# Threshold bit search in the penalty selection: the candidate carried directly, with two fewer dependent steps per bit

A Trainium2 kernel in raw Bass, reviewed for correctness before it was run.

## The reference

~~~python
import numpy as np
import jax
import jax.numpy as jnp
def _softmax(x, axis=-1):
    return jax.nn.softmax(x, axis=axis)
def _gelu(x):
    return jax.nn.gelu(x, approximate=True)
def _silu(x):
    return jax.nn.silu(x)
def _sigmoid(x):
    return jax.nn.sigmoid(x)
def _layernorm(x, axis=-1, eps=1e-05):
    m = jnp.mean(x, axis=axis, keepdims=True)
    v = jnp.var(x, axis=axis, keepdims=True)
    return (x - m) / jnp.sqrt(v + eps)
def _scatter_add(tgt, idx, src, axis=0):
    return tgt.at[idx].add(src)
def _segment_sum(src, seg, n):
    return jax.ops.segment_sum(src, seg, n)
kernel_name = 'mk_prb_d2_jaxref_r4_b96cab'
def setup_inputs(seed: int=0):
    np.random.seed(seed)
    _w = jnp.asarray
    def _L0_attn_setup():
        import jax, jax.numpy as jnp
        import numpy as np
        N_HEAD = 16
        MIN_CTX = 64
        FULL_CTX = 256
        def _pruning_ratio(T):
            if T < MIN_CTX:
                return 1.0
            if T >= FULL_CTX:
                return 0.2
            progress = (T - MIN_CTX) / (FULL_CTX - MIN_CTX)
            return 0.5 - 0.3 * progress
        key = jax.random.key(seed)
        ks = jax.random.split(key, 3)
        B, T, C = (2, 512, 256)
        x = jax.random.normal(ks[0], (B, T, C), jnp.float32)
        w_attn = jax.random.normal(ks[1], (3 * C, C), jnp.float32) * 0.02
        b_attn = jnp.zeros((3 * C,), jnp.float32)
        w_proj = jax.random.normal(ks[2], (C, C), jnp.float32) * 0.02
        b_proj = jnp.zeros((C,), jnp.float32)
        return {'x': x, 'w_attn': w_attn, 'b_attn': b_attn, 'w_proj': w_proj, 'b_proj': b_proj}
    _L0_attn_in = _L0_attn_setup()
    def _L0_ffn_setup():
        import jax, jax.numpy as jnp
        import numpy as np
        E, D, F, GATE_DIM = (8, 256, 1024, 16)
        B, T = (2, 512)
        key = jax.random.key(seed)
        ks = jax.random.split(key, 7)
        s = 0.02
        return {'hidden_states': jax.random.normal(ks[0], (B, T, D), dtype=jnp.float32), 'w_red': jax.random.normal(ks[1], (D, GATE_DIM), dtype=jnp.float32) * s, 'wg': jax.random.normal(ks[2], (E, GATE_DIM), dtype=jnp.float32), 'w1': jax.random.normal(ks[3], (E, D, F), dtype=jnp.float32) * s, 'b1': jax.random.normal(ks[4], (E, F), dtype=jnp.float32) * s, 'w2': jax.random.normal(ks[5], (E, F, D), dtype=jnp.float32) * s, 'b2': jax.random.normal(ks[6], (E, D), dtype=jnp.float32) * s}
    _L0_ffn_in = _L0_ffn_setup()
    def _L1_attn_setup():
        import jax, jax.numpy as jnp
        import numpy as np
        DIM = 256
        HEADS = 8
        DIM_QK = 64
        MAX_POS = 10
        SCALE = DIM_QK ** (-0.5)
        key = jax.random.key(seed)
        ks = jax.random.split(key, 6)
        b, n = (4, 512)
        x = jax.random.normal(ks[0], (b, n, DIM), dtype=jnp.float32)
        mask = jnp.ones((b, n), dtype=bool)
        s = DIM ** (-0.5)
        W_qk = jax.random.normal(ks[1], (DIM, DIM_QK * HEADS * 2), dtype=jnp.float32) * s
        W_v = jax.random.normal(ks[2], (DIM, DIM), dtype=jnp.float32) * s
        W_out = jax.random.normal(ks[3], (DIM, DIM), dtype=jnp.float32) * s
        b_out = jnp.zeros((DIM,), dtype=jnp.float32)
        conv = jax.random.normal(ks[4], (HEADS, 2 * MAX_POS + 1), dtype=jnp.float32) * 0.02
        return {'x': x, 'mask': mask, 'W_qk': W_qk, 'W_v': W_v, 'W_out': W_out, 'b_out': b_out, 'conv': conv}
    _L1_attn_in = _L1_attn_setup()
    def _L1_ffn_setup():
        import jax, jax.numpy as jnp
        import numpy as np
        D_MODEL, D_FF, RANK = (256, 1024, 64)
        B, S = (4, 1024)
        key = jax.random.key(seed)
        ks = jax.random.split(key, 7)
        return {'x': jax.random.normal(ks[0], (B, S, D_MODEL), dtype=jnp.float32), 'U1': jax.random.normal(ks[1], (D_MODEL, RANK), dtype=jnp.float32) * 0.02, 'V1': jax.random.normal(ks[2], (RANK, D_FF), dtype=jnp.float32) * 0.02, 'b1': jnp.zeros((D_FF,), dtype=jnp.float32), 'U2': jax.random.normal(ks[3], (D_FF, RANK), dtype=jnp.float32) * 0.02, 'V2': jax.random.normal(ks[4], (RANK, D_MODEL), dtype=jnp.float32) * 0.02, 'b2': jnp.zeros((D_MODEL,), dtype=jnp.float32)}
    _L1_ffn_in = _L1_ffn_setup()
    _d = {'L0_attn_x': _L0_attn_in['x'], 'L0_attn_w_attn': _L0_attn_in['w_attn'], 'L0_attn_b_attn': _L0_attn_in['b_attn'], 'L0_attn_w_proj': _L0_attn_in['w_proj'], 'L0_attn_b_proj': _L0_attn_in['b_proj'], 'L0_ffn_w_red': _L0_ffn_in['w_red'], 'L0_ffn_wg': _L0_ffn_in['wg'], 'L0_ffn_w1': _L0_ffn_in['w1'], 'L0_ffn_b1': _L0_ffn_in['b1'], 'L0_ffn_w2': _L0_ffn_in['w2'], 'L0_ffn_b2': _L0_ffn_in['b2'], 'L1_attn_mask': _L1_attn_in['mask'], 'L1_attn_W_qk': _L1_attn_in['W_qk'], 'L1_attn_W_v': _L1_attn_in['W_v'], 'L1_attn_W_out': _L1_attn_in['W_out'], 'L1_attn_b_out': _L1_attn_in['b_out'], 'L1_attn_conv': _L1_attn_in['conv'], 'L1_ffn_U1': _L1_ffn_in['U1'], 'L1_ffn_V1': _L1_ffn_in['V1'], 'L1_ffn_b1': _L1_ffn_in['b1'], 'L1_ffn_U2': _L1_ffn_in['U2'], 'L1_ffn_V2': _L1_ffn_in['V2'], 'L1_ffn_b2': _L1_ffn_in['b2']}
    _x0 = _d['L0_attn_x']
    _d['L0_attn_x'] = jax.random.normal(jax.random.fold_in(jax.random.key(seed), 1), (2, 2048, 256), dtype=_x0.dtype)
    del _x0
    return _d
def reference(L0_attn_x, L0_attn_w_attn, L0_attn_b_attn, L0_attn_w_proj, L0_attn_b_proj, L0_ffn_w_red, L0_ffn_wg, L0_ffn_w1, L0_ffn_b1, L0_ffn_w2, L0_ffn_b2, L1_attn_mask, L1_attn_W_qk, L1_attn_W_v, L1_attn_W_out, L1_attn_b_out, L1_attn_conv, L1_ffn_U1, L1_ffn_V1, L1_ffn_b1, L1_ffn_U2, L1_ffn_V2, L1_ffn_b2):
    def _L0_attn_ref(x, w_attn, b_attn, w_proj, b_proj):
        import jax, jax.numpy as jnp
        import numpy as np
        N_HEAD = 16
        MIN_CTX = 64
        FULL_CTX = 256
        def _pruning_ratio(T):
            if T < MIN_CTX:
                return 1.0
            if T >= FULL_CTX:
                return 0.2
            progress = (T - MIN_CTX) / (FULL_CTX - MIN_CTX)
            return 0.5 - 0.3 * progress
        B, T, C = x.shape
        nh = N_HEAD
        hd = C // nh
        neg_inf = jnp.float32(-jnp.inf)
        qkv = x @ w_attn.T + b_attn
        q, k, v = jnp.split(qkv, 3, axis=2)
        to_heads = lambda t: t.reshape(B, T, nh, hd).transpose(0, 2, 1, 3)
        q, k, v = (to_heads(q), to_heads(k), to_heads(v))
        att = jnp.einsum('bhid,bhjd->bhij', q, k) / jnp.sqrt(jnp.float32(hd))
        i = jnp.arange(T)
        causal = i[None, :] <= i[:, None]
        att = jnp.where(causal[None, None], att, neg_inf)
        S = jax.nn.relu(att[:, 0])
        S = S.at[..., 0].set(0.0)
        S = S * (1.0 - jnp.eye(T, dtype=S.dtype))
        S_shifted = jnp.concatenate([jnp.zeros((B, 1, T), S.dtype), S[:, :-1]], axis=1)
        FF = jnp.cumsum(S_shifted, axis=1)
        att = att - FF[:, None]
        ratio = _pruning_ratio(T)
        memory_budget = max(1, int(T * ratio))
        if ratio < 1.0:
            FF_mod = jnp.where(causal[None], FF, jnp.inf)
            sorted_idx = jnp.argsort(FF_mod, axis=-1)
            rank = jnp.argsort(sorted_idx, axis=-1)
            eff_k = jnp.minimum(memory_budget - 1, i + 1)
            keep = rank < eff_k[None, :, None]
            keep = keep | jnp.eye(T, dtype=bool)[None]
            att = jnp.where(keep[:, None], att, neg_inf)
        y = jax.nn.softmax(att, axis=-1) @ v
        y = y.transpose(0, 2, 1, 3).reshape(B, T, C)
        return y @ w_proj.T + b_proj
    def _L0_ffn_ref(hidden_states, w_red, wg, w1, b1, w2, b2):
        import jax, jax.numpy as jnp
        import numpy as np
        E, D, F, GATE_DIM = (8, 256, 1024, 16)
        B, T = (2, 512)
        b, t, c = hidden_states.shape
        x = hidden_states.reshape(-1, c)
        red = x @ w_red
        wg_n = wg / jnp.maximum(jnp.linalg.norm(wg, axis=1, keepdims=True), 0.0001)
        logits = red @ wg_n.T
        gates = jax.nn.softmax(logits, axis=1)
        idx = jnp.argmax(gates, axis=1)
        scores = jnp.take_along_axis(gates, idx[:, None], axis=1)
        h = jax.nn.gelu(jnp.einsum('td,edf->etf', x, w1) + b1[:, None, :], approximate=False)
        y = jnp.einsum('etf,efd->etd', h, w2) + b2[:, None, :]
        out = jnp.take_along_axis(y, idx[None, :, None], axis=0)[0]
        out = out * scores
        return out.reshape(b, t, c)
    def _L1_attn_ref(x, mask, W_qk, W_v, W_out, b_out, conv):
        import jax, jax.numpy as jnp
        import numpy as np
        DIM = 256
        HEADS = 8
        DIM_QK = 64
        MAX_POS = 10
        SCALE = DIM_QK ** (-0.5)
        b, n, _ = x.shape
        h, dqk = (HEADS, DIM_QK)
        dv = DIM // h
        qk = x @ W_qk
        q, k = jnp.split(qk, 2, axis=-1)
        v = x @ W_v
        q = q.reshape(b, n, h, dqk).transpose(0, 2, 1, 3)
        k = k.reshape(b, n, h, dqk).transpose(0, 2, 1, 3)
        v = v.reshape(b, n, h, dv).transpose(0, 2, 1, 3)
        dots = jnp.einsum('bhid,bhjd->bhij', q, k) * SCALE
        seq = jnp.arange(n)
        dist = jnp.clip(seq[None, :] - seq[:, None], -MAX_POS, MAX_POS) + MAX_POS
        bias = conv[:, dist]
        attn = jax.nn.softmax(dots + bias[None], axis=-1)
        out = jnp.einsum('bhij,bhjd->bhid', attn, v)
        out = out.transpose(0, 2, 1, 3).reshape(b, n, h * dv)
        return out @ W_out + b_out
    def _L1_ffn_ref(x, U1, V1, b1, U2, V2, b2):
        import jax, jax.numpy as jnp
        import numpy as np
        D_MODEL, D_FF, RANK = (256, 1024, 64)
        B, S = (4, 1024)
        P = jnp.einsum('bsd,dr->bsr', x, U1)
        H = jax.nn.gelu(jnp.einsum('bsr,rf->bsf', P, V1) + b1)
        Q = jnp.einsum('bsf,fr->bsr', H, U2)
        return jnp.einsum('bsr,rd->bsd', Q, V2) + b2
    x = L0_attn_x
    xn = _layernorm(x, axis=-1)
    x = x + _L0_attn_ref(xn, L0_attn_w_attn, L0_attn_b_attn, L0_attn_w_proj, L0_attn_b_proj) + _L0_ffn_ref(xn, L0_ffn_w_red, L0_ffn_wg, L0_ffn_w1, L0_ffn_b1, L0_ffn_w2, L0_ffn_b2)
    xn = _layernorm(x, axis=-1)
    x = x + _L1_attn_ref(xn, L1_attn_mask, L1_attn_W_qk, L1_attn_W_v, L1_attn_W_out, L1_attn_b_out, L1_attn_conv) + _L1_ffn_ref(xn, L1_ffn_U1, L1_ffn_V1, L1_ffn_b1, L1_ffn_U2, L1_ffn_V2, L1_ffn_b2)
    return x
_drawn_inputs = setup_inputs
def setup_inputs(seed=0):
    import zlib
    import numpy as np
    out = dict(_drawn_inputs(seed))
    spreads = {'L0_attn_b_attn': (0.0, 0.1),
     'L0_attn_b_proj': (0.0, 0.1),
     'L1_attn_b_out': (0.0, 2.0),
     'L1_ffn_b1': (0.0, 0.8),
     'L1_ffn_b2': (0.0, 2.0)}
    factors = {'L0_attn_w_attn': 3.175,
     'L0_ffn_w_red': 2.864,
     'L0_ffn_wg': 2.852,
     'L0_ffn_w1': 2.807,
     'L0_ffn_b1': 8.0,
     'L0_ffn_w2': 2.722,
     'L0_ffn_b2': 8.0,
     'L1_attn_conv': 64.0,
     'L1_ffn_U1': 8.0,
     'L1_ffn_V1': 8.0,
     'L1_ffn_U2': 8.0,
     'L1_ffn_V2': 8.0,
     'L1_attn_W_qk': 8.0,
     'L1_attn_W_v': 5.926,
     'L1_attn_W_out': 6.277}
    for name, (base, spread) in spreads.items():
        noise = np.random.default_rng([zlib.crc32(name.encode()), seed]).standard_normal(out[name].shape)
        drawn = base * np.exp(spread * noise) if base else spread * noise
        out[name] = jnp.asarray(drawn.astype(out[name].dtype))
    for name, factor in factors.items():
        out[name] = (out[name] * factor).astype(out[name].dtype)
    return out
~~~

## The kernel before

This version passed the check below.

Parts that the change does not touch are left out, as marked.

~~~python
from contextlib import ExitStack
import concourse.bass as bass
from concourse import mybir
F32 = mybir.dt.float32
BF16 = mybir.dt.bfloat16
I32 = mybir.dt.int32
I16 = mybir.dt.int16
U16 = mybir.dt.uint16
U32 = mybir.dt.uint32
ALU = mybir.AluOpType
ACT = mybir.ActivationFunctionType
AX = mybir.AxisListType
P = 128
CHUNK = 512
EPS = 1e-5
BIG = 1e30
def hold(engine, c):
    engine.sem_inc(c.passed, 1)
def build_constants(nc, c):
    with nc.semaphore("const_filled") as filled, nc.semaphore("const_made") as made, nc.Block() as block:
        @block.gpsimd
        def _(pool):
# ... lines 23 to 32 left out
def layernorm_transpose(nc, c, layer, X, XT, XN=None):
    with ExitStack() as ctx:
        sb = lambda n, s, d=F32: ctx.enter_context(nc.sbuf_tensor(f"{layer}_{n}", s, d))
# ... lines 36 to 44 left out
        xt_ps = ctx.enter_context(nc.psum_tensor(f"{layer}_ln_xt_ps", [P, 2, 2, CHUNK], F32))
# ... lines 46 to 51 left out
        def _(dve):
            dve.memset(eps[:], EPS).then_inc(eps_set, 1)
            with dve.Fori(0, 4) as it:
                for u in range(2):
# ... lines 56 to 67 left out
                    dve.scalar_tensor_tensor(newton[:, u, :], meanvar[:, u, :, 1], EPS, rstd[:, u, :],
                                             ALU.add, ALU.mult).then_inc(rstd_done, 1)
                    dve.wait_ge(rstd_done, g * 5 + 2)
                    dve.tensor_tensor(newton[:, u, :], newton[:, u, :], rstd[:, u, :], ALU.mult).then_inc(rstd_done, 1)
                    dve.wait_ge(rstd_done, g * 5 + 3)
                    dve.tensor_scalar(newton[:, u, :], newton[:, u, :], -0.5, 1.5, ALU.mult, ALU.add).then_inc(rstd_done, 1)
                    dve.wait_ge(rstd_done, g * 5 + 4)
                    dve.tensor_tensor(rstd[:, u, :], newton[:, u, :], rstd[:, u, :], ALU.mult).then_inc(rstd_done, 1)
                    dve.wait_ge(rstd_done, g * 5 + 5)
                    dve.wait_ge(xt_ready, g + 1)
# ... lines 78 to 132 left out
def project_qkv0(nc, c, XT, w_attn, b_attn, QS0, KS0, V0):
    NH, HD = 16, 16
    C = NH * HD
    SCALE = HD ** -0.5
    with ExitStack() as ctx:
        sb = lambda n, s, d=F32: ctx.enter_context(nc.sbuf_tensor(n, s, d))
# ... lines 139 to 150 left out
        proj_ps = ctx.enter_context(nc.psum_tensor("p0_proj", [P, 4, CHUNK], F32))
        v_ps = ctx.enter_context(nc.psum_tensor("p0_v_ps", [P, 4, CHUNK], F32))
# ... lines 153 to 160 left out
        def _(sp):
# ... lines 162 to 165 left out
            with sp.Fori(0, 4) as it:
                for u in range(2):
                    ch = it * 2 + u
                    b, t0 = ch // 4, (ch % 4) * CHUNK
                    for m in range(4):
                        sp.wait_ge(steps, ch * 16 + m * 4 + 4 + 1)
                        dst = QS0 if m < 2 else KS0
                        order = (high, high, high, mid, mid, low) if m < 2 else (high, mid, low, high, mid, high)
                        for term, part in enumerate(order):
                            sp.dma_start(dst[bass.ds(b * NH + 8 * (m % 2), 8), term * HD:(term + 1) * HD, bass.ds(t0, CHUNK)],
                                           part[:, m, :]).then_inc(split_stored[m], 16)
                    sp.wait_ge(v_copied, ch * 4 + 4 + 1)
# ... lines 178 to 255 left out
def experts_and_penalties(nc, c, XT, X, XN, XS, YS, w_red, wg, w1, b1, w2, b2, QS0, KS0, FFQ, FFK):
    NB, T, NH, HD = 2, 2048, 16, 16
    ROWS = 6 * HD
    BUDGET = int(T * 0.2) - 1
# ... lines 260 to 262 left out
    NE, F, GD, D = 8, 1024, 16, 256
    NT = 32
    SLOTS = 256
    BESIDE = (1, 3, 4, 4)
    TB = sum(BESIDE)
    first = lambda q4: sum(BESIDE[:q4])
    assert NB * TB >= NT * P // SLOTS + NE - 1
    NTILE = NB * TB + 2
    MOST = NT * P // SLOTS
    NF = F // P
    with ExitStack() as ctx:
        sb = lambda n, s, d=F32: ctx.enter_context(nc.sbuf_tensor(n, s, d))
        sem = c.sem
        ps = lambda n, s: ctx.enter_context(nc.psum_tensor(n, s, F32))
# ... lines 277 to 300 left out
        row_index = sb("e_row_index", [P, NTILE], U32)
        expert_index = sb("e_expert_index", [P, NTILE], U32)
        row_now = sb("e_row_now", [P, 2], U32)
        expert_now = sb("e_expert_now", [P, 2], U32)
        zeros = sb("e_zeros", [P, D])
        w1_sb = sb("e_w1", [P, 2, 2, F])
        w2_sb = sb("e_w2", [P, 2, NF, D])
        b1_sb = sb("e_b1", [P, 2, NF])
        b2_sb = sb("e_b2", [P, 2, D])
        xt = w1_sb[:, :, :, 0:CHUNK]
        xs = sb("e_xs", [P, 2, 2, D])
        xsT = sb("e_xsT", [P, 2, 2, SLOTS])
        hid = sb("e_hid", [P, 2, SLOTS])
        y_sb = sb("e_y_sb", [P, 2, 2, D])
        q0 = sb("s_q0", [ROWS, CHUNK], BF16)
        k0 = sb("s_k0", [ROWS, T], BF16)
        S = sb("s_S", [P, 2, T])
        carry = sb("s_carry", [P, T])
        FF = sb("s_FF", [P, 4, T])
        FFT = sb("s_FFT", [P, T // P, CHUNK])
        upper = sb("s_upper", [P, 4, T], I16)
        thr = sb("s_thr", [P, 4])
        upper_thr = sb("s_upper_thr", [P, 4])
        thr_bits = sb("s_thr_bits", [P, 4], I32)
        lower_bits = sb("s_lower_bits", [P, 4], I32)
        cand = sb("s_cand", [P, 4])
        bit = sb("s_bit", [P, 4])
        below = sb("s_below", [P, 4])
        take = sb("s_take", [P, 4])
        need = sb("s_need", [P, 4])
        less, equal = (FFT[:, 2 * i:2 * i + 2, :].rearrange("p j q -> p (j q)").bitcast(BF16) for i in range(2))
        h_ps = ps("e_h_ps", [P, 2, CHUNK])
        y_ps = ps("e_y_ps", [P, 4, CHUNK])
        small_loaded, norm, redT_ready, redT_done, logit_ready, logit_done = (
            sem("small_loaded"), sem("norm"), sem("redT_ready"), sem("redT_done"), sem("logit_ready"), sem("logit_done"))
        pick, place, rank_ready, counted = sem("pick"), sem("place"), sem("rank_ready"), sem("counted")
        xt_loaded = [sem(f"xt_loaded{u}") for u in range(2)]
        zeroed, cleared, rows_loaded, sorted_rows = sem("zeroed"), sem("cleared"), sem("rows_loaded"), sem("sorted_rows")
        index_set = sem("index_set")
        xs_loaded = [sem(f"xs_loaded{u}") for u in range(2)]
        w_loaded = [sem(f"w_loaded{u}") for u in range(2)]
        ys_stored = [sem(f"ys_stored{u}") for u in range(2)]
        xsT_ready, xsT_done = sem("xsT_ready"), sem("xsT_done")
        h_ready, h_done, y_ready, y_done = sem("h_ready"), sem("h_done"), sem("y_ready"), sem("y_done")
        order_set, exp_done = sem("order_set"), sem("exp_done")
        gathered = [sem(f"gathered{u}") for u in range(4)]
        head0_loaded, s_raw, s_pos, s_masked = sem("head0_loaded"), sem("s_raw"), sem("s_pos"), sem("s_masked")
        sums_ready, ff_done, ff_masked, chain = sem("sums_ready"), sem("ff_done"), sem("ff_masked"), sem("chain")
        kept, ff_final, fft_ready, fft_done = sem("kept"), sem("ff_final"), sem("fft_ready"), sem("fft_done")
        ff_stored, fft_stored, ff_free = sem("ff_stored"), sem("fft_stored"), sem("ff_free")
        NBIT, LOW, HALF = 31, 16, float(1 << 15)
        first_tile = lambda q4: 3 if q4 == 0 else 0
        block_steps = lambda q4: 4 + NBIT * (8 - first_tile(q4)) + 1 + 4 + 11 * (4 - first_tile(q4))
        sel_steps = lambda b, q4: b * sum(map(block_steps, range(4))) + sum(map(block_steps, range(q4)))
        with nc.Block() as block:
            @block.sync
            def _(sp):
                sp.dma_start(w_red_sb[:], w_red.rearrange("(h p) r -> p h r", p=P)).then_inc(small_loaded, 16)
                sp.dma_start(wg_sb[:], wg).then_inc(small_loaded, 16)
                sp.wait_ge(zeroed, 1)
                sp.dma_start(XS.rearrange("(p n) d -> p n d", p=P), zeros[:].rearrange("p (a d) -> p a d", a=1).broadcast_to([P, NB * TB * SLOTS // P, D])).then_inc(cleared, 16)
                sp.dma_start(FFT[:], XN.rearrange("p (j n) d -> p j (n d)", n=2)).then_inc(rows_loaded, 16)
                with sp.Fori(0, 4) as it:
                    for u in range(2):
                        ch = it * 2 + u
                        sp.wait_ge(redT_ready, ch + 1)
                        sp.dma_start(xt[:, u, :, :], XT[bass.ds(ch, 1), :, :, :].rearrange("a p h t -> (a p) h t")).then_inc(xt_loaded[u], 16)
            @block.gpsimd
            def _(pool):
                pool.iota(order[:], pattern=[[1, NE]], base=-NE, channel_multiplier=0,
                          allow_small_or_imprecise_dtypes=True).then_inc(order_set, 1)
                pool.memset(zeros[:], 0.0).then_inc(zeroed, 1)
                pool.iota(multiples[:], pattern=[[SLOTS, MOST]], base=0, channel_multiplier=0,
                          allow_small_or_imprecise_dtypes=True).then_inc(counted, 1)
# ... lines 375 to 414 left out
            def _(dve):
                dve.sem_inc(logit_done, 1)
                dve.wait_ge(small_loaded, 32)
                dve.tensor_tensor_reduce(wg_sq[:], wg_sb[:], wg_sb[:], 1.0, 0.0, ALU.mult, ALU.add, accum_out=wg_norm[:]).then_inc(norm, 1)
                dve.wait_ge(norm, 2)
                dve.tensor_scalar(wg_norm[:], wg_norm[:], 1e-4, None, ALU.max).then_inc(norm, 1)
                dve.wait_ge(norm, 3)
                dve.reciprocal(wg_norm[:], wg_norm[:]).then_inc(norm, 1)
                dve.wait_ge(norm, 4)
                dve.tensor_scalar(wg_sb[:], wg_sb[:], wg_norm[:, 0:1], None, ALU.mult).then_inc(norm, 1)
                dve.wait_ge(logit_ready, 1 + 1)
                dve.tensor_copy(wgT[:], y_ps[0:GD, 3, 0:NE]).then_inc(norm, 1)
# ... lines 427 to 430 left out
                over = lambda a: a[:].rearrange("p (t a) -> p t a", a=1).broadcast_to([P, NT, NE])
                dve.tensor_reduce(col[:], logits[:], AX.X, ALU.max).then_inc(pick, 1)
                dve.wait_ge(pick, 1)
                dve.tensor_tensor(gates[:], logits[:], over(col), ALU.subtract).then_inc(pick, 1)
# ... lines 435 to 438 left out
                dve.wait_ge(pick, 4)
                dve.tensor_tensor(gates[:], gates[:], over(col), ALU.mult).then_inc(pick, 1)
                dve.wait_ge(pick, 5)
                dve.tensor_reduce(col[:], gates[:], AX.X, ALU.max).then_inc(pick, 1)
                dve.wait_ge(pick, 6)
                dve.tensor_tensor(logits[:], gates[:], over(col), ALU.is_equal).then_inc(pick, 1)
                dve.wait_ge(pick, 7)
                dve.wait_ge(order_set, 1)
                dve.tensor_tensor(logits[:], logits[:], order[:].rearrange("p (a e) -> p a e", a=1).broadcast_to([P, NT, NE]), ALU.mult).then_inc(pick, 1)
                dve.wait_ge(pick, 8)
                dve.tensor_reduce(col[:], logits[:], AX.X, ALU.min).then_inc(pick, 1)
                dve.wait_ge(pick, 9)
                dve.tensor_tensor(logits[:], logits[:], over(col), ALU.is_equal).then_inc(pick, 1)
                dve.wait_ge(pick, 10)
                dve.tensor_tensor(gates[:], gates[:], logits[:], ALU.mult).then_inc(pick, 1)
                dve.wait_ge(pick, 11)
                dve.tensor_reduce(token_gate[:], gates[:], AX.X, ALU.max).then_inc(place, 1)
                dve.wait_ge(rank_ready, 2)
                dve.tensor_copy(rank[:], h_ps[:, 0, 0:NT * NE].rearrange("p (t e) -> p t e", e=NE)).then_inc(place, 1)
# ... lines 458 to 470 left out
                dve.wait_ge(place, n + 2)
                dve.tensor_tensor_scan(ends[:], c.ones[:, 0:NE], tiles[:], 0.0, ALU.mult, ALU.add).then_inc(place, 1)
                dve.wait_ge(place, n + 3)
                dve.tensor_tensor(starts[:], ends[:], tiles[:], ALU.subtract).then_inc(place, 1)
                dve.wait_ge(place, n + 4)
                dve.tensor_scalar(starts[:], starts[:], float(SLOTS), None, ALU.mult).then_inc(place, 1)
                dve.wait_ge(place, n + 5)
                dve.tensor_tensor(slot[:, 0:NT, :], slot[:, 0:NT, :], by_expert(starts), ALU.add).then_inc(place, 1)
                dve.wait_ge(place, n + 6)
                dve.tensor_tensor(slot[:, 0:NT, :], slot[:, 0:NT, :], rank[:], ALU.add).then_inc(place, 1)
                dve.wait_ge(place, n + 7)
                dve.tensor_tensor(slot[:, 0:NT, :], slot[:, 0:NT, :], logits[:], ALU.mult).then_inc(place, 1)
                dve.wait_ge(place, n + 8)
                dve.tensor_reduce(col[:], slot[:, 0:NT, :], AX.X, ALU.add).then_inc(place, 1)
# ... lines 485 to 490 left out
                dve.wait_ge(place, n + 12)
                dve.tensor_scalar(expert[:], expert[:], float(NE - 1), None, ALU.min).then_inc(place, 1)
                dve.wait_ge(place, n + 13)
                dve.tensor_copy(expert_index[:], expert[:]).then_inc(place, 1)
                dve.tensor_scalar(row_index[:], expert[:], float(P), partition[:, 0:1], ALU.mult, ALU.add).then_inc(place, 1)
        gather = lambda pool, out, table, index: pool.indirect_dma_start(
            out, None, table, bass.IndirectOffsetOnAxis(ap=index, axis=0))
        with nc.Block() as block:
            @block.sync
# ... lines 500 to 523 left out
            def _(pool):
                for t in range(NT):
                    pool.indirect_dma_start(XS, bass.IndirectOffsetOnAxis(ap=slot_index[:, t:t + 1], axis=0),
                                            FFT[:, t // 2, (t % 2) * D:(t % 2 + 1) * D], None).then_inc(sorted_rows, 16)
                def load_weights(j, u, n):
                    pool.tensor_copy(row_now[:, u:u + 1], row_index[:, j]).then_inc(index_set, 1)
# ... lines 530 to 589 left out
            def _(act):
                act.sem_inc(y_done, 1)
                act.sem_inc(xsT_done, 1)
                with act.Fori(0, NB) as b:
                    for q4 in range(4):
                        e = blocks(b, q4)
                        for t in range(4):
                            for ch in range(q4 + 1):
                                n = ff_chunks(b, q4, t) + ch
                                w = min(CHUNK, (4 * q4 + t + 1) * P - ch * CHUNK)
                                act.wait_ge(s_raw, n + 1 + 1)
                                act.wait_ge(sums_ready, ff_chunks(b, q4, max(0, t - 1)) * 2 + 1)
                                act.activation(S[:, t % 2, ch * CHUNK:ch * CHUNK + w], h_ps[:, (t * (q4 + 1) + ch) % 2, 0:w], ACT.Relu).then_inc(s_pos, 1)
                        for v in range(BESIDE[q4]):
# ... lines 604 to 612 left out
                        for J in range(4 * (q4 + 1)):
                            c0 = max(0, J - 4 * q4) * P
                            act.wait_ge(fft_ready, b * 40 + 4 * tri(q4) + J + 1)
                            act.activation(FFT[:, J, c0:CHUNK], y_ps[:, J % 4, c0:CHUNK], ACT.Copy).then_inc(fft_done, 1)
            @block.tensor
            def _(pe):
# ... lines 619 to 621 left out
                with pe.Fori(0, NB) as b:
                    for q4 in range(4):
# ... lines 624 to 679 left out
                        for J in range(nj):
                            if J >= 4:
                                pe.wait_ge(fft_done, b * 40 + 4 * tri(q4) + J - 3)
                            for t in range(max(0, J - 4 * q4), 4):
                                last = pe.transpose(y_ps[:, J % 4, t * P:(t + 1) * P], FF[:, t, J * P:(J + 1) * P], c.ident[:])
                            last.then_inc(fft_ready, 1)
                        pe.wait_ge(fft_done, b * 40 + 4 * tri(q4) + nj)
            @block.vector
            def _(dve):
                with dve.Fori(0, NB) as b:
                    for q4 in range(4):
# ... lines 691 to 693 left out
                        for t in range(4):
                            for ch in range(nch):
                                n = ff_chunks(b, q4, t) + ch
                                k = t * nch + ch
                                w = min(CHUNK, (4 * q4 + t + 1) * P - ch * CHUNK)
                                dve.wait_ge(sums_ready, n * 2 + 2 + 1)
                                have = min(w, max(0, (4 * q4 + t) * P - ch * CHUNK))
                                if have:
                                    dve.wait_ge(ff_done, n)
                                    old = slice(ch * CHUNK, ch * CHUNK + have)
                                    dve.tensor_tensor(FF[:, t, old], y_ps[:, 2 * (k % 2), 0:have], carry[:, old], ALU.add)
                                    m = dve.tensor_tensor(carry[:, old], y_ps[:, 2 * (k % 2) + 1, 0:have], carry[:, old], ALU.add)
                                if have < w:
                                    new = slice(ch * CHUNK + have, ch * CHUNK + w)
                                    dve.tensor_copy(FF[:, t, new], y_ps[:, 2 * (k % 2), have:w])
                                    m = dve.tensor_copy(carry[:, new], y_ps[:, 2 * (k % 2) + 1, have:w])
                                m.then_inc(ff_done, 1)
                        t0 = first_tile(q4)
                        nt = 4 - t0
                        v = sel_steps(b, q4)
                        dve.wait_ge(ff_masked, (bi + 1) * 4)
                        dve.wait_ge(sorted_rows, NT * 16)
                        def search(part, n_bits, start, v):
                            dve.memset(thr[:], start).then_inc(chain, 1)
                            dve.memset(bit[:], float(1 << (n_bits - 1))).then_inc(chain, 1)
                            v += 2
                            with dve.Fori(0, n_bits) as i:
                                w = v + i * (4 + nt)
                                dve.wait_ge(chain, w)
                                dve.tensor_scalar(cand[:], thr[:], bit[:, 0:1], None, ALU.add).then_inc(chain, 1)
                                for t in range(t0, 4):
                                    n_keys = (4 * q4 + t + 1) * P
                                    dve.wait_ge(chain, w + 1 + max(0, t - t0 - 1))
                                    dve.tensor_scalar((less, equal)[t % 2][:, 0:n_keys], part[:, t, 0:n_keys], cand[:, t:t + 1], 0.0,
                                                      ALU.is_lt, ALU.add, accum_out=below[:, t:t + 1]).then_inc(chain, 1)
                                dve.wait_ge(chain, w + 1 + nt)
                                dve.tensor_scalar(take[:, t0:4], below[:, t0:4], BUDGET - 0.5, None, ALU.is_lt).then_inc(chain, 1)
                                dve.wait_ge(chain, w + 2 + nt)
                                dve.scalar_tensor_tensor(thr[:, t0:4], take[:, t0:4], bit[:, 0:1], thr[:, t0:4], ALU.mult, ALU.add).then_inc(chain, 1)
                                dve.wait_ge(chain, w + 3 + nt)
                                dve.tensor_scalar(bit[:], bit[:], 0.5, None, ALU.mult).then_inc(chain, 1)
                            return v + n_bits * (4 + nt)
                        halves = lambda t, n: FF[:, t, 0:n].bitcast(I16).rearrange("p (n two) -> p n two", two=2)
                        for t in range(t0, 4):
                            n_keys = (4 * q4 + t + 1) * P
                            dve.tensor_copy(upper[:, t, 0:n_keys], halves(t, n_keys)[:, :, 1]).then_inc(chain, 1)
                        v = search(upper, NBIT - LOW, 0.0, v + nt)
                        dve.wait_ge(chain, v)
                        dve.tensor_copy(upper_thr[:], thr[:]).then_inc(chain, 1)
                        dve.wait_ge(chain, v + 1)
                        v += 1
                        for t in range(t0, 4):
                            n_keys = (4 * q4 + t + 1) * P
                            low = halves(t, n_keys)[:, :, 0].bitcast(U16)
                            dve.tensor_scalar(S[:, 0, 0:n_keys], upper[:, t, 0:n_keys], upper_thr[:, t:t + 1], float(1 << LOW),
                                              ALU.subtract, ALU.mult).then_inc(chain, 1)
                            dve.wait_ge(chain, v + 1)
                            dve.scalar_tensor_tensor(S[:, 0, 0:n_keys], S[:, 0, 0:n_keys], -HALF, low, ALU.add, ALU.add).then_inc(chain, 1)
                            dve.wait_ge(chain, v + 2)
                            dve.tensor_scalar(upper[:, t, 0:n_keys], S[:, 0, 0:n_keys], -HALF, HALF - 1, ALU.max, ALU.min).then_inc(chain, 1)
                            dve.wait_ge(chain, v + 3)
                            v += 3
                        v = search(upper, LOW, -HALF, v)
                        dve.wait_ge(chain, v)
                        dve.tensor_scalar(lower_bits[:], thr[:], HALF, None, ALU.add).then_inc(chain, 1)
                        dve.tensor_copy(thr_bits[:], upper_thr[:]).then_inc(chain, 1)
                        dve.wait_ge(chain, v + 2)
                        dve.tensor_scalar(thr_bits[:], thr_bits[:], LOW, None, ALU.logical_shift_left).then_inc(chain, 1)
                        dve.wait_ge(chain, v + 3)
                        dve.tensor_tensor(thr_bits[:], thr_bits[:], lower_bits[:], ALU.bitwise_or).then_inc(chain, 1)
                        s1 = v + 4
                        dve.wait_ge(chain, s1)
                        for t in range(t0, 4):
                            n_keys = (4 * q4 + t + 1) * P
                            th = thr_bits[:].bitcast(F32)[:, t:t + 1]
                            v = s1 + (t - t0) * 7
                            dve.tensor_scalar(equal[:, 0:n_keys], FF[:, t, 0:n_keys], th, None, ALU.is_equal)
                            dve.tensor_scalar(less[:, 0:n_keys], FF[:, t, 0:n_keys], th, 0.0, ALU.is_lt, ALU.add,
                                              accum_out=below[:, t:t + 1]).then_inc(chain, 1)
                            dve.wait_ge(chain, v + 1)
                            dve.tensor_scalar(need[:, t:t + 1], below[:, t:t + 1], -1.0, float(BUDGET), ALU.mult, ALU.add).then_inc(chain, 1)
                            dve.tensor_tensor_scan(S[:, 0, 0:n_keys], c.ones[:, 0:1].broadcast_to([P, n_keys]), equal[:, 0:n_keys], 0.0,
                                                   ALU.mult, ALU.add).then_inc(chain, 1)
                            dve.wait_ge(chain, v + 3)
                            dve.scalar_tensor_tensor(equal[:, 0:n_keys], S[:, 0, 0:n_keys], need[:, t:t + 1], equal[:, 0:n_keys],
                                                     ALU.is_le, ALU.mult).then_inc(chain, 1)
                            dve.wait_ge(chain, v + 4)
                            dve.tensor_tensor(less[:, 0:n_keys], less[:, 0:n_keys], equal[:, 0:n_keys], ALU.add).then_inc(chain, 1)
                            dve.wait_ge(chain, v + 5)
                            dve.tensor_scalar(less[:, 0:n_keys], less[:, 0:n_keys], 0.5, BIG, ALU.is_lt, ALU.mult).then_inc(chain, 1)
                            dve.wait_ge(chain, v + 6)
                            dve.tensor_tensor(FF[:, t, 0:n_keys], FF[:, t, 0:n_keys], less[:, 0:n_keys], ALU.add).then_inc(chain, 1)
                            dve.wait_ge(chain, v + 7)
                        dve.sem_inc(kept, 1)
        with nc.Block() as block:
# ... lines 789 to 794 left out
            def _(dve):
                for t in range(NT):
                    dve.wait_ge(gathered[t // 8], 8 * 16)
                    dve.scalar_tensor_tensor(X[:, t, :], rows(t), token_gate[:, t:t + 1], X[:, t, :], ALU.mult, ALU.add)
def selective_attention(nc, c, QS0, KS0, V0, FFQ, FFK, Y0):
    NB, T, NH, HD = 2, 2048, 16, 16
    ROWS = 6 * HD
    KR = ROWS + 3
    NG, GH = 4, 4
    NS = 4 * NG
    NKB = 3
# ... lines 806 to 808 left out
    with ExitStack() as ctx:
        sb = lambda n, s, d=F32: ctx.enter_context(nc.sbuf_tensor(n, s, d))
        sem = c.sem
        ps = lambda n, s: ctx.enter_context(nc.psum_tensor(n, s, F32))
        FF = sb("a0_FF", [P, 4, T])
        FFT = sb("a0_FFT", [P, T // P, CHUNK])
# ... lines 815 to 854 left out
        def _(pool):
            pool.sem_inc(t_added[1], 1)
            with pool.Fori(0, NB) as b:
                for q4 in range(4):
# ... lines 859 to 867 left out
                    for s in range(4 * q4, 4 * q4 + 4):
                        for J in range(4 * (q4 + 1)):
                            c0 = max(0, J - 4 * q4) * P
                            out = probs[:, buffer(s, J), 2:4, c0:CHUNK]
                            pool.wait_ge(t_copied, key_steps(b, s) + J + 1 + 1)
                            pool.tensor_tensor(out, out, FFT[:, J:J + 1, c0:CHUNK].broadcast_to([P, 2, CHUNK - c0]), ALU.subtract).then_inc(t_added[1], 1)
        @block.sync
        def _(sp):
            sp.sem_inc(y_stored, 16)
            with sp.Fori(0, NB) as b:
                def load_qk(s):
                    q4, u, h, W = s // 4, s % NKB, b * NH + (s % 4) * GH, CHUNK * (s // 4 + 1)
                    sp.wait_ge(pv_done, b * NS + max(0, s - 2) + 1)
                    sp.dma_start(kg[0:ROWS, u, :, 0:W], KS0[bass.ds(h, GH), :, 0:W].rearrange("h r t -> r h t")).then_inc(qk_loaded[u], 16)
                    sp.dma_start(qg[0:ROWS, u, :, :], QS0[bass.ds(h, GH), :, q4 * CHUNK:(q4 + 1) * CHUNK].rearrange("h r t -> r h t")).then_inc(qk_loaded[u], 16)
                def load_v(s):
                    q4, g, u = s // 4, s % 4, s % 2
                    sp.wait_ge(pv_done, b * NS + max(0, s - 1) + 1)
                    sp.dma_start(vg[:, u, 0:4 * (q4 + 1)], V0[bass.ds(b, 1), :, 0:4 * (q4 + 1), g * GH:(g + 1) * GH, :].rearrange("a p j h e -> (a p) j h e")).then_inc(v_loaded[u], 16)
                def load_penalties(q4):
# ... lines 888 to 912 left out
        def _(act):
            act.sem_inc(o_copied, 1)
            act.sem_inc(t_copied, 1)
            with act.Fori(0, NB) as b:
# ... lines 917 to 921 left out
                def copy_scores(s, J):
                    c0 = max(0, J - 4 * (s // 4)) * P
                    act.wait_ge(t_ready[1], key_steps(b, s) + J + 1)
                    act.activation(probs[:, buffer(s, J), 2:4, c0:CHUNK], t_ps[:, 2:4, c0:CHUNK], ACT.Copy).then_inc(t_copied, 1)
# ... lines 926 to 928 left out
                for s in range(NS):
# ... lines 930 to 935 left out
                    for J in range(nj):
                        c0 = max(0, J - 4 * q4) * P
                        if J + 1 < nj:
                            copy_scores(s, J + 1)
# ... lines 940 to 1027 left out
        def _(dve):
# ... lines 1029 to 1032 left out
            with dve.Fori(0, NB) as b:
# ... lines 1034 to 1044 left out
                def maxima(s):
                    gi = b * NS + s
                    dve.wait_ge(max_done, max_chunks(b, s) + 16 * (s // 4 + 1))
                    dve.tensor_reduce(neg_max[:], part_max[:, :, 0:s // 4 + 1], AX.X, ALU.max, negate=True).then_inc(nm_steps, 1)
                    dve.wait_ge(nm_steps, gi * 4 + 1)
                    dve.tensor_copy(nm_parts[:, 0], neg_max[:]).then_inc(nm_steps, 1)
# ... lines 1051 to 1056 left out
                def outputs(s):
# ... lines 1058 to 1063 left out
                    dve.tensor_tensor(y[:], turned[:, :, :, 0:HD], recip[:].rearrange("p t (h a) -> p t h a", a=1).broadcast_to([P, 4, GH, HD]),
                                      ALU.mult).then_inc(y_steps, 1)
                for s in range(NS):
                    q4, g, nj = s // 4, s % 4, 4 * (s // 4 + 1)
# ... lines 1068 to 1092 left out
def project_out(nc, c, layer, Y, X, w, bias, w_is_transposed):
    D = 256
    with ExitStack() as ctx:
        sb = lambda n, s, d=F32: ctx.enter_context(nc.sbuf_tensor(f"{layer}_{n}", s, d))
        sem = lambda n: c.sem(f"{layer}_{n}")
        ps = lambda n, s: ctx.enter_context(nc.psum_tensor(f"{layer}_{n}", s, F32))
        w_in = sb("o_w_in", [P, 2, D])
        W = sb("o_W", [P, 2, D])
# ... lines 1101 to 1170 left out
def project_qkv1(nc, c, XT, W_qk, W_v, QA1, KA1, V1):
    NH, DQ, D = 8, 64, 256
    SCALE = DQ ** -0.5
    with ExitStack() as ctx:
        sb = lambda n, s, d=F32: ctx.enter_context(nc.sbuf_tensor(n, s, d))
        sem = c.sem
        ps = lambda n, s: ctx.enter_context(nc.psum_tensor(n, s, F32))
# ... lines 1178 to 1200 left out
        def _(sp):
            with sp.Fori(0, 4) as it:
                for u in range(2):
                    ch = it * 2 + u
                    b, t0 = ch // 4, (ch % 4) * CHUNK
                    for m in range(8):
                        sp.wait_ge(full_ready, ch * 8 + m + 1 + 1)
                        dst = QA1 if m < 4 else KA1
                        sp.dma_start(dst[bass.ds(b * NH + 2 * (m % 4), 2), 0:DQ, bass.ds(t0, CHUNK)], full[:, m, :]).then_inc(full_stored[m], 16)
                    sp.wait_ge(v_copied, ch + 1 + 1)
                    sp.dma_start(V1[bass.ds(b, 1), :, bass.ds((ch % 4) * 4, 4), :, :].rearrange("a p j h e -> (a p) j (h e)"),
# ... lines 1212 to 1260 left out
BAND = 9
BW = P + 2 * BAND
def bias_operands(nc, c, conv, QA1, KA1, EXT, BQ, BK):
    NH, NT, T, NREL = 8, 16, 2048, 21
    L = BW + P - 1
    FAR = (L - NREL) // 2
    with ExitStack() as ctx:
        sb = lambda n, s, d=F32: ctx.enter_context(nc.sbuf_tensor(n, s, d))
# ... lines 1269 to 1314 left out
        def _(dve):
# ... lines 1316 to 1325 left out
            for h in range(NH):
                dve.tensor_scalar(base[:, h, :], before[:], cb[0:NT, h, 0:1], None, ALU.mult).then_inc(base_half, 1)
                dve.wait_ge(base_half, h + 1)
                dve.scalar_tensor_tensor(base[:, h, :], after[:], cb[0:NT, h, NREL - 1:NREL], base[:, h, :],
                                         ALU.mult, ALU.add).then_inc(base_done, 1)
            dve.wait_ge(band_loaded, 16)
            first, last = slice(0, BAND), slice(P + BAND, BW)
# ... lines 1333 to 1335 left out
def relative_attention(nc, c, QA1, KA1, V1, BQ, BK, Y1):
    NB, T, NH, DQ, DV = 2, 2048, 8, 64, 32
    NT = T // P
    SR, ONE, KR = DQ + NT, 96, 97
    GH = 4
    NG = NH // GH
    NS = NG * 4
    NCH = T // CHUNK
    MC = 16 * NCH
    B2, R2 = 96, 112
    with ExitStack() as ctx:
        sb = lambda n, s, d=F32: ctx.enter_context(nc.sbuf_tensor(n, s, d))
        sem = c.sem
        ps = lambda n, s: ctx.enter_context(nc.psum_tensor(n, s, F32))
# ... lines 1350 to 1490 left out
        def _(pe):
# ... lines 1492 to 1494 left out
            with pe.Fori(0, NB) as b:
                def max_chunk(s, k):
                    gi, g, q4 = b * NS + s, s // 4, s % 4
                    h, t, ch = k // (4 * NCH), k // NCH % 4, k % NCH
                    if k == 0:
                        pe.wait_ge(q_high, (gi + 1) * 4)
                        pe.wait_ge(q_mid, gi + 1)
                        pe.wait_ge(bq_loaded, (b * NG + g + 1) * 16)
                        pe.wait_ge(y_steps, b * NS * 2 + 2 * max(0, s - 1) + 1)
                    if k % MC % (4 * NCH) == 0 and q4 == 0:
                        pe.wait_ge(k_high, (b * NG + g) * 3 * GH + 3 * h + 3)
# ... lines 1506 to 1580 left out
        def _(dve):
# ... lines 1582 to 1588 left out
            with dve.Fori(0, NB) as b:
# ... lines 1590 to 1596 left out
                def maxima(s):
# ... lines 1598 to 1600 left out
                    for k in range(MC):
# ... lines 1602 to 1604 left out
                        dve.wait_ge(max_ready, gi * MC + k + 1)
                        dve.tensor_reduce(part_max[:, h * 4 + t, ch:ch + 1], max_ps[:, k % 2, :], AX.X, ALU.max).then_inc(max_done, 1)
                    dve.wait_ge(max_done, (gi + 1) * MC)
                    dve.tensor_reduce(neg_max[:], part_max[:], AX.X, ALU.max, negate=True).then_inc(nm_ready, 1)
                def outputs(s):
                    gi = b * NS + s
# ... lines 1611 to 1615 left out
                    dve.tensor_tensor(y[:], turned(0), recip[:].rearrange("p t (h a) -> p t h a", a=1).broadcast_to([P, 4, GH, DV]),
                                      ALU.mult).then_inc(y_steps, 1)
                q_rest(0)
                maxima(0)
# ... lines 1620 to 1626 left out
def lowrank_ffn(nc, c, XT, X, U1, V1w, b1, U2, V2, b2):
    D, R, F = 256, 64, 1024
    NF = F // P
    with ExitStack() as ctx:
        sb = lambda n, s, d=F32: ctx.enter_context(nc.sbuf_tensor(n, s, d))
        sem = c.sem
        ps = lambda n, s: ctx.enter_context(nc.psum_tensor(n, s, F32))
# ... lines 1634 to 1712 left out
def build(nc, x, w_attn, b_attn, w_proj, b_proj, w_red, wg, w1, b1, w2, b2,
          W_qk, W_v, W_out, b_out, conv, U1, V1w, fb1, U2, V2, fb2, out):
    scratch = lambda n, s, d=F32: nc.dram_tensor(n, s, d, kind="Internal").ap()
    XT = scratch("XT", (8, P, 2, CHUNK))
    XN = scratch("XN", (P, 32, 256))
    XS = scratch("XS", (24 * 256, 256))
    YS = scratch("YS", (24 * 256, 256))
# ... lines 1720 to 1722 left out
    FFQ = scratch("FFQ", (8, P, 4, 2048))
    FFK = scratch("FFK", (8, P, 16, CHUNK))
# ... lines 1725 to 1730 left out
    EXT = scratch("EXT", (P, 16 * (BW + P - 1)))
    BQ = scratch("BQ", (8, P, BW))
    BK = scratch("BK", (8, P, BW))
    tokens = lambda a: a.rearrange("b (n p) d -> p (b n) d", p=P)
    with ExitStack() as ctx:
        sb = lambda n, s, d=F32: ctx.enter_context(nc.sbuf_tensor(n, s, d))
# ... lines 1737 to 1743 left out
        def sem(name):
            taken.append(nc.alloc_semaphore(name=f"s{c.stage}_{name}"))
            return taken[-1]
        c.sem = sem
        c.passed = ctx.enter_context(nc.semaphore("passed"))
        X = sb("X", [P, 32, 256])
        x_moved = ctx.enter_context(nc.semaphore("x_moved"))
# ... lines 1751 to 1779 left out
_INS = ['L0_attn_x', 'L0_attn_w_attn', 'L0_attn_b_attn', 'L0_attn_w_proj', 'L0_attn_b_proj', 'L0_ffn_w_red', 'L0_ffn_wg',
        'L0_ffn_w1', 'L0_ffn_b1', 'L0_ffn_w2', 'L0_ffn_b2', 'L1_attn_W_qk', 'L1_attn_W_v', 'L1_attn_W_out', 'L1_attn_b_out',
        'L1_attn_conv', 'L1_ffn_U1', 'L1_ffn_V1', 'L1_ffn_b1', 'L1_ffn_U2', 'L1_ffn_V2', 'L1_ffn_b2']
def kernel(**inputs):
# ... lines 1784 to 1788 left out
    for name in _INS:
        a = np.ascontiguousarray(inputs[name])
        arrays[f"in_{name}_dram"] = a
        args.append(nc.dram_tensor(f"in_{name}_dram", a.shape, mybir.dt.from_np(a.dtype), kind="ExternalInput").ap())
    out = nc.dram_tensor("out_dram", (2, 2048, 256), F32, kind="ExternalOutput").ap()
# ... lines 1794 to 1797 left out
~~~

## The change

The selection finds, per query row, the largest threshold that has fewer than BUDGET penalties below it, by a binary search over 15 upper and then 16 lower bits on the Vector engine. Instead of keeping `thr` and forming `cand = thr + bit` on every trip, the new code keeps `cand` itself. It is moved by `take * bit - bit / 2`, with the negative half step held in a fifth column of `bit`. This drops one small instruction and two waits per bit. The threshold is recovered at the end as `cand - 0.5`, and the small follow-up operations now touch only the columns of active tiles.

~~~diff
--- before.py
+++ after.py
@@ -318,14 +318,13 @@
         carry = sb("s_carry", [P, T])
         FF = sb("s_FF", [P, 4, T])
         FFT = sb("s_FFT", [P, T // P, CHUNK])
         upper = sb("s_upper", [P, 4, T], I16)
-        thr = sb("s_thr", [P, 4])
         upper_thr = sb("s_upper_thr", [P, 4])
         thr_bits = sb("s_thr_bits", [P, 4], I32)
         lower_bits = sb("s_lower_bits", [P, 4], I32)
         cand = sb("s_cand", [P, 4])
-        bit = sb("s_bit", [P, 4])
+        bit = sb("s_bit", [P, 5])
         below = sb("s_below", [P, 4])
         take = sb("s_take", [P, 4])
         need = sb("s_need", [P, 4])
         less, equal = (FFT[:, 2 * i:2 * i + 2, :].rearrange("p j q -> p (j q)").bitcast(BF16) for i in range(2))
@@ -349,9 +348,9 @@
         kept, ff_final, fft_ready, fft_done = sem("kept"), sem("ff_final"), sem("fft_ready"), sem("fft_done")
         ff_stored, fft_stored, ff_free = sem("ff_stored"), sem("fft_stored"), sem("ff_free")
         NBIT, LOW, HALF = 31, 16, float(1 << 15)
         first_tile = lambda q4: 3 if q4 == 0 else 0
-        block_steps = lambda q4: 4 + NBIT * (8 - first_tile(q4)) + 1 + 4 + 11 * (4 - first_tile(q4))
+        block_steps = lambda q4: 6 + NBIT * (7 - first_tile(q4)) + 1 + 4 + 11 * (4 - first_tile(q4))
         sel_steps = lambda b, q4: b * sum(map(block_steps, range(4))) + sum(map(block_steps, range(q4)))
         with nc.Block() as block:
             @block.sync
             def _(sp):
@@ -713,34 +712,32 @@
                         v = sel_steps(b, q4)
                         dve.wait_ge(ff_masked, (bi + 1) * 4)
                         dve.wait_ge(sorted_rows, NT * 16)
                         def search(part, n_bits, start, v):
-                            dve.memset(thr[:], start).then_inc(chain, 1)
-                            dve.memset(bit[:], float(1 << (n_bits - 1))).then_inc(chain, 1)
-                            v += 2
+                            dve.memset(bit[:, 0:4], float(1 << (n_bits - 1))).then_inc(chain, 1)
+                            dve.memset(bit[:, 4:5], -float(1 << (n_bits - 2))).then_inc(chain, 1)
+                            dve.memset(cand[:], start + float(1 << (n_bits - 1))).then_inc(chain, 1)
+                            v += 3
                             with dve.Fori(0, n_bits) as i:
-                                w = v + i * (4 + nt)
-                                dve.wait_ge(chain, w)
-                                dve.tensor_scalar(cand[:], thr[:], bit[:, 0:1], None, ALU.add).then_inc(chain, 1)
+                                w = v + i * (3 + nt)
                                 for t in range(t0, 4):
                                     n_keys = (4 * q4 + t + 1) * P
-                                    dve.wait_ge(chain, w + 1 + max(0, t - t0 - 1))
+                                    dve.wait_ge(chain, w + max(0, t - t0 - 1))
                                     dve.tensor_scalar((less, equal)[t % 2][:, 0:n_keys], part[:, t, 0:n_keys], cand[:, t:t + 1], 0.0,
                                                       ALU.is_lt, ALU.add, accum_out=below[:, t:t + 1]).then_inc(chain, 1)
+                                dve.wait_ge(chain, w + nt)
+                                dve.scalar_tensor_tensor(take[:, t0:4], below[:, t0:4], BUDGET - 0.5, bit[:, t0:4], ALU.is_lt, ALU.mult).then_inc(chain, 1)
                                 dve.wait_ge(chain, w + 1 + nt)
-                                dve.tensor_scalar(take[:, t0:4], below[:, t0:4], BUDGET - 0.5, None, ALU.is_lt).then_inc(chain, 1)
-                                dve.wait_ge(chain, w + 2 + nt)
-                                dve.scalar_tensor_tensor(thr[:, t0:4], take[:, t0:4], bit[:, 0:1], thr[:, t0:4], ALU.mult, ALU.add).then_inc(chain, 1)
-                                dve.wait_ge(chain, w + 3 + nt)
+                                dve.scalar_tensor_tensor(cand[:, t0:4], take[:, t0:4], bit[:, 4:5], cand[:, t0:4], ALU.add, ALU.add).then_inc(chain, 1)
                                 dve.tensor_scalar(bit[:], bit[:], 0.5, None, ALU.mult).then_inc(chain, 1)
-                            return v + n_bits * (4 + nt)
+                            return v + n_bits * (3 + nt)
                         halves = lambda t, n: FF[:, t, 0:n].bitcast(I16).rearrange("p (n two) -> p n two", two=2)
                         for t in range(t0, 4):
                             n_keys = (4 * q4 + t + 1) * P
                             dve.tensor_copy(upper[:, t, 0:n_keys], halves(t, n_keys)[:, :, 1]).then_inc(chain, 1)
                         v = search(upper, NBIT - LOW, 0.0, v + nt)
                         dve.wait_ge(chain, v)
-                        dve.tensor_copy(upper_thr[:], thr[:]).then_inc(chain, 1)
+                        dve.tensor_scalar(upper_thr[:, t0:4], cand[:, t0:4], -0.5, None, ALU.add).then_inc(chain, 1)
                         dve.wait_ge(chain, v + 1)
                         v += 1
                         for t in range(t0, 4):
                             n_keys = (4 * q4 + t + 1) * P
@@ -754,14 +751,14 @@
                             dve.wait_ge(chain, v + 3)
                             v += 3
                         v = search(upper, LOW, -HALF, v)
                         dve.wait_ge(chain, v)
-                        dve.tensor_scalar(lower_bits[:], thr[:], HALF, None, ALU.add).then_inc(chain, 1)
-                        dve.tensor_copy(thr_bits[:], upper_thr[:]).then_inc(chain, 1)
+                        dve.tensor_scalar(lower_bits[:, t0:4], cand[:, t0:4], HALF - 0.5, None, ALU.add).then_inc(chain, 1)
+                        dve.tensor_copy(thr_bits[:, t0:4], upper_thr[:, t0:4]).then_inc(chain, 1)
                         dve.wait_ge(chain, v + 2)
-                        dve.tensor_scalar(thr_bits[:], thr_bits[:], LOW, None, ALU.logical_shift_left).then_inc(chain, 1)
+                        dve.tensor_scalar(thr_bits[:, t0:4], thr_bits[:, t0:4], LOW, None, ALU.logical_shift_left).then_inc(chain, 1)
                         dve.wait_ge(chain, v + 3)
-                        dve.tensor_tensor(thr_bits[:], thr_bits[:], lower_bits[:], ALU.bitwise_or).then_inc(chain, 1)
+                        dve.tensor_tensor(thr_bits[:, t0:4], thr_bits[:, t0:4], lower_bits[:, t0:4], ALU.bitwise_or).then_inc(chain, 1)
                         s1 = v + 4
                         dve.wait_ge(chain, s1)
                         for t in range(t0, 4):
                             n_keys = (4 * q4 + t + 1) * P
~~~

## The check

The check is the build for the chip, then a run in the instruction-level simulator with its race detector on. The run must end, and the outputs must be finite and agree with the reference within bounds. The ways it can end:

A. it passes
B. a data race: two accesses to the same memory (SBUF, PSUM or DRAM) that nothing orders, a PSUM bank conflict among them
C. a semaphore race: a wait that different increments can meet, or an increment or clear that is not ordered with a wait and can change what the wait sees
D. deadlock or hang: instructions wait on each other for ever, whether the build finds the cycle, the simulator stops, or the run times out
E. NaN or inf turns up in an output or on the way
F. wrong values: finite, but they differ from the reference by more than the check allows
G. a read of memory that was never written or still holds another tile's data, or an access out of bounds
H. the build refuses the kernel: no space, an operand or instruction that the hardware rules do not allow, or a check of the builder such as low-precision accumulation
I. the chip stops the program with an error

## The review, before the run

**Recurrence.** The old state satisfies cand_i = thr_i + bit_i. The next candidate is thr_i + t·bit_i + bit_i/2, which equals cand_i + t·bit_i − bit_i/2.
- The code computes `take = (below < BUDGET - 0.5) * bit`, then `(take + bit[:, 4:5]) + cand`.
- Column 4 starts at −2^(n−2) against 2^(n−1) in columns 0 to 3, and one `tensor_scalar(bit[:], bit[:], 0.5, ...)` halves all five. The −1/2 ratio therefore holds on every trip.
- The first candidate is 2^14 for the upper search and −32768 + 32768 = 0 for the lower one, as before.
- After n trips `bit` is 0.5, so cand = thr + 0.5. `cand - 0.5` gives `upper_thr`, and `cand + (HALF - 0.5)` gives thr + 32768.
- Only the final candidate is fractional. All magnitudes stay within 2^16, so fp32 is exact and the int32 outputs receive integers.

**Increments of `chain` per trip.** There are nt counts, one `take`, one `cand` and one `bit`, which makes nt + 3. This matches `w = v + i * (3 + nt)`. The three memsets match `v += 3`.

**Increments per block.**
- For q4 = 0 (nt = 1): 1 + (3 + 15·4) + 1 + 3 + (3 + 16·4) + 4 + 7 = 146. `block_steps` gives 6 + 31·4 + 5 + 11 = 146.
- For q4 > 0 (nt = 4): 4 + 108 + 1 + 12 + 115 + 4 + 28 = 272. `block_steps` gives 6 + 31·7 + 5 + 44 = 272.
- Later waits through `sel_steps` therefore stay aligned over all q4 and both b. No visible wait asks for an increment that comes after it, and all visible increments are on one in-order queue.

**Read after write.** The Trainium skill, in "VectorE: DVE Perf Modes", says the pipeline drain alone does not make a same-engine read-after-write safe, so each one needs a wait.
- Counts read `cand` after `wait_ge(chain, w)`. This covers the memsets on trip 0 and the previous trip's `cand` and `bit` updates later.
- `take` reads `below` after `w + nt`, when all counts have finished.
- The `cand` update reads `take` after `w + 1 + nt`.
- `upper_thr` and `lower_bits` read `cand` after the full returned `v`.

**Scratch reuse.** `(less, equal)[t % 2]` is rewritten at t0+2 after `w + 1` and at t0+3 after `w + 2`. Each wait covers the previous writer of that buffer. Tiles t0 and t0+1 use different buffers.

**Least trusted place.** The `cand` update reads `bit[:, 4:5]`, and the next instruction overwrites `bit[:]` with no wait; the old wait at `w + 3 + nt` is gone.
- This is only a write after a read on one engine, in program order.
- The version that passed has the same shape: `FF[:, t, old]` is computed from `carry[:, old]`, and the next Vector instruction writes `carry[:, old]` with no wait.
- The detector therefore accepts the pattern. The remaining difference is that the read here is a pointer scalar.
- The other readers of `bit`, the `take` operations, are covered by `w + 1 + nt`. The new `bit` is read only after the next `w`.

**Reinitialisation.** The second search's memsets come after `v + 1` and the per-tile `v + 3` waits, so the read of `cand` by `upper_thr` has finished. The next block starts after `v + 7`.

**Uninitialised columns.** At q4 = 0 only column 3 is active. `upper_thr`, `lower_bits` and `thr_bits` are written and read on `t0:4`, and later users index only t ≥ t0. Narrowing the `thr_bits` chain leaves no read of an unwritten column. `take` and `below` are also restricted to `t0:4`.

**Legality and space.** `scalar_tensor_tensor` with an immediate, with a pointer scalar, with a comparison followed by mult, and in place on its second tensor all appear in the passing version. Removing `thr` frees 16 bytes per partition and `bit` grows by 4. No visible line still uses `thr`.

Chances: A 90%, B 4%, C 1%, D 1%, E 0.5%, F 1.5%, G 0.5%, H 1%, I 0.5%.

Forecast: A

## The result

The version failed with a data race.

~~~text
RaceCondition: Single-core race (core 0)
WRITE(s_bit) without proper synchronization with prior op READ(s_bit) which is DVE instruction #394, but this WRITE is only synchronized with DVE instructions through #393.
Prior Instruction I-5058 : DVE TensorScalarPtr wait:S[s2_chain]>=R[DVE_tmp_5055] out=[dt.float32@s_cand_set+3:[[4, 128], [1, 1]]] in=[dt.float32@s_take_set+3:[[4, 128], [1, 1]], dt.float32@s_bit_set+4:[[5, 128], [1, 1]], dt.float32@s_cand_set+3:[[4, 128], [1, 1]]] op0=AluOpType.add reverse0=False op1=AluOpType.add reverse1=False apply_transpose=False is_tensor_scalar_addr=False is_scalar_tensor_tensor=True is_tensor_tensor_scan=False negate_second_output=False  update:S[s2_chain]++1
Current Instruction I-5059 : DVE TensorScalarPtr out=[dt.float32@s_bit_set:[[5, 128], [1, 5]]] in=[dt.float32@s_bit_set:[[5, 128], [1, 5]], 0.5] op0=AluOpType.mult reverse0=False op1=AluOpType.bypass reverse1=False apply_transpose=False is_tensor_scalar_addr=False is_scalar_tensor_tensor=False is_tensor_tensor_scan=False negate_second_output=False  update:S[s2_chain]++1
~~~

## The repair

A later version passed the same check. Against the failing version:

~~~diff
--- before.py
+++ after.py
@@ -707,34 +707,35 @@
                                     dve.tensor_copy(FF[:, t, new], y_ps[:, 2 * (k % 2), have:w])
                                     m = dve.tensor_copy(carry[:, new], y_ps[:, 2 * (k % 2) + 1, have:w])
                                 m.then_inc(ff_done, 1)
                         t0 = first_tile(q4)
                         nt = 4 - t0
                         v = sel_steps(b, q4)
                         dve.wait_ge(ff_masked, (bi + 1) * 4)
                         dve.wait_ge(sorted_rows, NT * 16)
                         def search(part, n_bits, start, v):
-                            dve.memset(bit[:, 0:4], float(1 << (n_bits - 1))).then_inc(chain, 1)
-                            dve.memset(bit[:, 4:5], -float(1 << (n_bits - 2))).then_inc(chain, 1)
+                            dve.memset(bit[:, 0:4], float(1 << n_bits)).then_inc(chain, 1)
+                            dve.memset(bit[:, 4:5], -float(1 << (n_bits - 1))).then_inc(chain, 1)
                             dve.memset(cand[:], start + float(1 << (n_bits - 1))).then_inc(chain, 1)
                             v += 3
                             with dve.Fori(0, n_bits) as i:
                                 w = v + i * (3 + nt)
                                 for t in range(t0, 4):
                                     n_keys = (4 * q4 + t + 1) * P
-                                    dve.wait_ge(chain, w + max(0, t - t0 - 1))
+                                    dve.wait_ge(chain, w + (0, 0, 1, 3)[t - t0])
                                     dve.tensor_scalar((less, equal)[t % 2][:, 0:n_keys], part[:, t, 0:n_keys], cand[:, t:t + 1], 0.0,
                                                       ALU.is_lt, ALU.add, accum_out=below[:, t:t + 1]).then_inc(chain, 1)
-                                dve.wait_ge(chain, w + nt)
+                                    if t == t0:
+                                        dve.tensor_scalar(bit[:], bit[:], 0.5, None, ALU.mult).then_inc(chain, 1)
+                                dve.wait_ge(chain, w + 1 + nt)
                                 dve.scalar_tensor_tensor(take[:, t0:4], below[:, t0:4], BUDGET - 0.5, bit[:, t0:4], ALU.is_lt, ALU.mult).then_inc(chain, 1)
-                                dve.wait_ge(chain, w + 1 + nt)
+                                dve.wait_ge(chain, w + 2 + nt)
                                 dve.scalar_tensor_tensor(cand[:, t0:4], take[:, t0:4], bit[:, 4:5], cand[:, t0:4], ALU.add, ALU.add).then_inc(chain, 1)
-                                dve.tensor_scalar(bit[:], bit[:], 0.5, None, ALU.mult).then_inc(chain, 1)
                             return v + n_bits * (3 + nt)
                         halves = lambda t, n: FF[:, t, 0:n].bitcast(I16).rearrange("p (n two) -> p n two", two=2)
                         for t in range(t0, 4):
                             n_keys = (4 * q4 + t + 1) * P
                             dve.tensor_copy(upper[:, t, 0:n_keys], halves(t, n_keys)[:, :, 1]).then_inc(chain, 1)
                         v = search(upper, NBIT - LOW, 0.0, v + nt)
                         dve.wait_ge(chain, v)
                         dve.tensor_scalar(upper_thr[:, t0:4], cand[:, t0:4], -0.5, None, ALU.add).then_inc(chain, 1)
                         dve.wait_ge(chain, v + 1)
~~~

## Which parts matter

Each of these was run through the same check:

- only the part of the repair at lines 716 to 717 (from `dve.memset(bit[:, 0:4], float(1 << (n_bits - 1))).then_inc(chain, 1)`) of the failing version: failed with a data race, as before
- only the part of the repair at lines 724 to 731 (from `dve.wait_ge(chain, w + max(0, t - t0 - 1))`) of the failing version: passed the check

## Why

**The fault.** Two neighbouring instructions at the end of a bit trip cause it:

`dve.scalar_tensor_tensor(cand[:, t0:4], take[:, t0:4], bit[:, 4:5], cand[:, t0:4], ALU.add, ALU.add)`

`dve.tensor_scalar(bit[:], bit[:], 0.5, None, ALU.mult)`

The first reads `bit[:, 4:5]` as its per-partition scalar. The second overwrites all five columns of `bit`, with no wait between them. The old code had `dve.wait_ge(chain, w + 3 + nt)` at this point, between the `thr` update that read `bit[:, 0:1]` and the halving.

**The message.** It matches these lines. I-5058 reads `s_bit_set+4`, and I-5059 writes `s_bit_set:[[5, 128], [1, 5]]`. The output of I-5058, `s_cand_set+3`, is one column wide, so `t0` is 3 and the block is q4 = 0, with nt = 1.

In a trip the increments come as one count, `take`, `cand`, `bit`. The last wait before the write is `w + 1 + nt` = w + 2. That proves the count and `take` finished, and nothing later. This fits "only synchronized with DVE instructions through #393", with the `cand` update as #394. That update does raise `s2_chain`, but the write does not wait for it.

**What the repair does.** It moves the halving behind the first count of the trip, under the wait for `w`. From the second trip on, `w` includes the previous trip's `cand` increment, so the read of `bit[:, 4:5]` has completed before the halving. On the first trip, `w` covers the three memsets. This is a real completion order, so it cures the race and does not merely silence the check. It costs no extra wait.

The rest of that part follows from the move. The halving is now the trip's second increment, so `take` waits for `w + 1 + nt` and `cand` for `w + 2 + nt`. The table `(0, 0, 1, 3)` keeps the reuse of `less` and `equal` ordered: the count at t0+2 needs increment 1, and the count at t0+3 needs increment 3. A trip still raises `chain` by 3 + nt.

**Which part matters.** Lines 724 to 731 alone passed the check. Lines 716 to 717 alone still raced. The doubled memsets therefore have no part in the race.

They do belong to the arithmetic. With the halving before first use, `bit` must start at 2^n so that the first trip uses 2^(n−1). Without them, every step is half as large, `cand` stays between 2^(n−2) and 3·2^(n−2) above `start`, and the last move is a quarter. It then no longer ends at the threshold plus 0.5. The check passed all the same, so it did not resolve that error in the threshold. How far the outputs moved is not shown.

A smaller repair would put `dve.wait_ge(chain, w + 2 + nt)` before the halving in the failing version, at the price of one wait per bit. Not run.

**Not settled.** The passing version reads `carry[:, old]` as a tensor input and overwrites it in the next Vector instruction without a wait. Nothing shows why the detector accepted that pair and refused this one. The scalar operand is one difference, and the unequal read and write patterns are another. The trip, and which of the two searches raised the message, are not settled either.

## On a chip

Nothing shown settles harm on a chip. The Trainium skill, in "VectorE: DVE Perf Modes", reports stale data for an unwaited same-engine read after write, but says nothing of a `[P,1]` scalar overwritten by the next instruction. If the write did overtake the read, `cand` would move by a wrong step.

## The review in hindsight

The review found the exact place and named it least trusted, but chose A. The step that failed is "The detector therefore accepts the pattern. The remaining difference is that the read here is a pointer scalar." It assumed that an accepted pair of tensor reads and writes on `carry` also covers a scalar operand, and then went on without closing the difference it had just stated.

The printed code offered a closer precedent. In the old version the `thr` update read `bit[:, 0:1]` as a scalar, the next instruction halved `bit`, and `dve.wait_ge(chain, w + 3 + nt)` stood between them. That was the same buffer with the same kind of read, and it had a wait. The review even noted that this wait was gone. It also wrote that the overwrite comes "with no wait", so it knew that the `cand` update was covered by none.

The message raises no objection to the counts, `block_steps`, the final `cand - 0.5` or the reuse of scratch, but a run that ends in a race does not confirm them. The repaired version keeps `block_steps`, the number of increments per trip and the final `cand - 0.5`, and it passed.

## What to carry to other kernels

When an edit removes a wait, list every operand the instruction before it reads, per-partition scalars included, and check each against what the next instruction writes. Being next in one engine's queue did not satisfy the detector here. One accepted write after a read did not show that another would be accepted. A pass within bounds also does not prove a search exact, since the run with half-sized steps passed.
